# A change to a kernel

A Trainium2 kernel in raw Bass. Each change is traced through the code before it is run; then its result is given, and at the end why.

## The inputs

From the reference program:

~~~python
kernel_name = 'mk_xattn_seq_d4_seqx_r8_1d9a0a'
~~~

The reference program's inputs, by name, type and shape:

~~~text
x: float32 [16, 128, 256]
ctx_2048: float32 [16, 128, 256]
mask_1x1xSxS2_fc1: float32 [1, 1, 128, 128]
mask_Bx1xSxS2_ff1: float32 [16, 1, 128, 128]
L0_xattn_ln1_s: float32 [256]
L0_xattn_ln1_b: float32 [256]
L0_xattn_w_qkv: float32 [256, 768]
L0_xattn_b_qkv: float32 [768]
L0_xattn_w_ao: float32 [256, 256]
L0_xattn_b_ao: float32 [256]
L0_xattn_ln2_s: float32 [256]
L0_xattn_ln2_b: float32 [256]
L0_xattn_w_q: float32 [256, 256]
L0_xattn_b_q: float32 [256]
L0_xattn_w_kv: float32 [256, 512]
L0_xattn_b_kv: float32 [512]
L0_xattn_w_co: float32 [256, 256]
L0_xattn_b_co: float32 [256]
L0_xattn_ln3_s: float32 [256]
L0_xattn_ln3_b: float32 [256]
L0_xattn_w1: float32 [256, 1024]
L0_xattn_b1: float32 [1024]
L0_xattn_w2: float32 [1024, 256]
L0_xattn_b2: float32 [256]
L1_xattn_Wqkv0: float32 [3072, 128]
L1_xattn_Wqkv1: float32 [3072, 128]
L1_xattn_Winj0: float32 [3072, 128]
L1_xattn_Winj1: float32 [3072, 128]
L1_xattn_Wo: float32 [128, 1024]
L1_xattn_bo: float32 [128]
L1_xattn_r_w_bias: float32 [16, 64]
L2_xattn_Wq: float32 [16, 128]
L2_xattn_bq: float32 [16]
L2_xattn_Wk: float32 [16, 128]
L2_xattn_bk: float32 [16]
L2_xattn_Wv: float32 [128, 128]
L2_xattn_bv: float32 [128]
L3_xattn_theta_w: float32 [64, 128]
L3_xattn_theta_b: float32 [64]
L3_xattn_phi_w: float32 [64, 128]
L3_xattn_phi_b: float32 [64]
L3_xattn_g_w: float32 [64, 128]
L3_xattn_g_b: float32 [64]
L3_xattn_w_w: float32 [128, 64]
L3_xattn_w_b: float32 [128]
L3_xattn_bn_gamma: float32 [128]
L3_xattn_bn_beta: float32 [128]
L3_xattn_bn_mean: float32 [128]
L3_xattn_bn_var: float32 [128]
~~~

## The kernel

This version passes the check below. Parts that the changes do not touch are left out, as marked.

~~~python
from contextlib import ExitStack
import numpy as np
import concourse.bass as bass
from concourse import mybir
F32 = mybir.dt.float32
F32R = mybir.dt.float32r
ALU = mybir.AluOpType
ACT = mybir.ActivationFunctionType
AX = mybir.AxisListType
P = 128
B = 16
D = 256
G = 4
# ... lines 14 to 16 left out
QUAD = 4
F0 = 1024
H1, HD1 = 16, 64
NQ = H1 * HD1
BANK = 512
class Event:
    def __init__(self, ctx, nc, name, per, unit=1, credit=1):
        self.sem = ctx.enter_context(nc.semaphore(name))
        self.per, self.unit, self.credit = per * unit, unit, credit
    def at(self, i, k=0):
        return self.sem, (i + 1) * self.per + (k + 1) * self.unit
class Banks:
# ... lines 29 to 35 left out
    def psum(self, name):
        return self.banks[self.place[name][0]]
    def free(self, name, i):
        j, k = self.place[name]
        return self.out_ev[j].at(i, k - 1)
    def full(self, name, i):
        j, k = self.place[name]
        return self.full_ev[j].at(i, k)
    def out(self, name, i):
        j, k = self.place[name]
        return self.out_ev[j].at(i, k)
    def fills(self, name):
        return self.full_ev[self.place[name][0]].sem
    def reads(self, name):
        return self.out_ev[self.place[name][0]].sem
# ... lines 51 to 57 left out
ROWS = {n: k * D for k, n in enumerate(("bv0", "bao", "bcv", "bco", "b2", "bvpg"))}
def program(nc, x, ctx_in, ctxT, smask, cmask, cols_in, rows_in, wqkv_in, wao_in, wq_in, wkv_in, wco_in,
            w1_in, w2_in, wz_in, wi_in, wo_in, wqk2_in, wvpg_in, theta_in, ww_in, out, dbg=None, phases="ABC"):
    with ExitStack() as ctx:
        def sb(name, shape, c=ctx):
            return c.enter_context(nc.sbuf_tensor(name, shape, F32))
        psum = ctx.enter_context(nc.psum_tensor("psum", [P, 8, BANK], F32))
        xs = sb("xs", [P, B, D])
        ident = sb("ident", [P, P])
        mean_w = sb("mean_w", [P, P])
# ... lines 68 to 73 left out
        def col(name, k=0, n=1, p=P):
            at = COLS[name][0] + k
            return cols[0:p, at:at + n]
# ... lines 77 to 93 left out
def layer0(nc, v):
    (psum, xs, ident, mean_w, cols, half_neg, col) = (v[n] for n in (
        "psum", "xs", "ident", "mean_w", "cols", "half_neg", "col"))
    (l1_weights_in, wz0_raw, wz1_raw, wi0_raw) = (v[n] for n in ("l1_weights_in", "wz0_raw", "wz1_raw", "wi0_raw"))
    NB = 2
    TOK = NB * P
    R0 = B // NB
    U = NB * H0 // QUAD
    STEPS = 2 * U
    RE, RT, RK = 4, 2, 4
    L_E, L_T, L_P, L_V, LEAD_K = 1, 3, 4, 5, 2
    PAIR_ROWS = 2 * HD0
    with ExitStack() as ctx:
        def sb(name, shape):
            return ctx.enter_context(nc.sbuf_tensor(name, shape, F32))
        def sem(name):
            return ctx.enter_context(nc.semaphore(name))
        events = []
        def event(name, per, unit=1, credit=1):
            e = Event(ctx, nc, name, per, unit, credit)
            events.append(e)
            return e
        rows = sb("rows", [P, len(ROWS) * D])
# ... lines 117 to 156 left out
        turn_bank = psum[:, 2, :]
        pv_bank = psum[:, 3, :]
# ... lines 159 to 201 left out
        def pair(j, g, off):
# ... lines 203 to 214 left out
        def at(event, j, g, s):
            w = unit(j, g, s)
            return event.at(w[3], w[4]) if w else None
# ... lines 218 to 271 left out
        def _(pool):
# ... lines 273 to 286 left out
            def inverse_std(i, k):
                pool.wait_ge(*mean_var_done[k].at(i))
                pool.tensor_tensor(var_eps[:, k, :], mean_var[:, k, :, 1], eps[:, :], ALU.add)\
                    .then_inc(var_eps_done[k].sem, 1)
                pool.wait_ge(*var_eps_done[k].at(i))
                pool.tensor_tensor(rstd[:, k, :], var_eps[:, k, :], half_neg[:, 0:NB], ALU.pow)\
                    .then_inc(rstd_done[k].sem, 1)
# ... lines 294 to 315 left out
            def body(j, g):
# ... lines 317 to 338 left out
        def _(pe):
# ... lines 340 to 343 left out
            def full(name, ins):
                ins.then_inc(banks_of(name).fills(name), 1)
# ... lines 346 to 408 left out
            def turn(ri, n):
                pe.wait_ge(*probs_done.at(ri, n))
                pe.wait_ge(*probsT_done.at(ri, n - 1))
                for h in range(QUAD):
                    last = nc.tensor.transpose(turn_bank[:, h * P:(h + 1) * P],
                                               ring_e[:, n % RE, h * P:(h + 1) * P], ident[:, :])
                last.then_inc(turned.sem, 1)
            def times_v(a, i, u, ri, n):
                b, quad = divmod(u, QUAD)
                half, q = divmod(quad, 2)
                pe.wait_ge(*probsT_done.at(ri, n))
                if u == 0:
                    pe.wait_ge(*(middle.out("cv", i) if a else entry.out("v", i)))
                if q == 0:
                    pe.wait_ge(*heads_out.at(ri, n // 2 - 1))
                for j in range(QUAD):
                    at = (2 * j + q) * PAIR_ROWS
                    last = nc.tensor.matmul(pv_bank[j * PAIR_ROWS:(j + 1) * PAIR_ROWS, 0:P],
                                            vm[a][:, b, half, at:at + PAIR_ROWS],
                                            ring_t[:, n % RT, j * P:(j + 1) * P], start=q == 0, stop=q == 1)
                last.then_inc(pv_done.sem, 1)
            def body(j, g):
# ... lines 431 to 453 left out
        def _(act):
# ... lines 455 to 475 left out
            def work(name, i, j, g):
                scale = HD0 ** -0.5
                if name[0] == "T":
                    k = int(name[1])
                    act.wait_ge(*(entry.full("v", i - 1), middle.full("cq", i - 1), post.full("f3", i - 1))[k])
# ... lines 481 to 498 left out
            def copy_turned(ri, n):
                act.wait_ge(*turned.at(ri, n))
                act.wait_ge(*pv_done.at(ri, n - RT))
                nc.scalar.copy(ring_t[:, n % RT, :], turn_bank).then_inc(probsT_done.sem, 1)
            def copy_heads(a, i, u, ri, n):
                b, quad = divmod(u, QUAD)
                if u == 1:
                    act.wait_ge(*(post.full("co", i - 1) if a else middle.full("o", i - 1)))
                act.wait_ge(*pv_done.at(ri, n))
                nc.scalar.copy(oT[a][:, quad // 2, b * P:(b + 1) * P], pv_bank[:, 0:P]).then_inc(heads_out.sem, 1)
            def body(j, g):
# ... lines 510 to 527 left out
        def _(dve):
# ... lines 529 to 544 left out
            def spread_values(i, name, a, bias, j, g):
                banks = banks_of(name)
                dve.wait_ge(*banks.full(name, i))
                wait_unit(dve, pv_done, j, g, U - 1 if a else -1)
                for b in range(NB):
                    dst = vm[a][:, b, :, :].rearrange("p c (j t w) -> p (c j) t w", t=4, w=HD0)[:, :, 0:4:3, :]
                    last = nc.vector.tensor_tensor(
                        dst, banks.psum(name)[:, b * D:(b + 1) * D].rearrange("p (j t w) -> p j t w", t=2, w=HD0),
                        row(bias).rearrange("p (j t w) -> p j t w", t=2, w=HD0), ALU.add)
                last.then_inc(banks.reads(name), 1)
            def add_product(i, name, dst, src, k):
                banks = banks_of(name)
                dve.wait_ge(*banks.full(name, i))
                dve.wait_ge(*residual_biased[k].at(i))
                dve.wait_ge(*residual_biased[k + 1].at(i - 1))
                nc.vector.tensor_tensor(dst[:, :, :].rearrange("p b d -> p (b d)"), banks.psum(name),
                                        src[:, :, :].rearrange("p b d -> p (b d)"), ALU.add)\
                    .then_inc(banks.reads(name), 1)
                dve.wait_ge(*banks.out(name, i))
                statistics(i, k + 1, dst)
            def polynomial(i, f):
                t, h = ring_g[:, f % 2, :], ring_h[:, f % 2, :]
                dve.wait_ge(*post.out(f"f{f}", i))
                nc.vector.tensor_scalar(t, t, 0.044715, 1.0, ALU.mult, ALU.add).then_inc(h_poly.sem, 1)
                dve.wait_ge(*h_poly.at(i, f))
                nc.vector.tensor_tensor(t, t, h, ALU.mult).then_inc(h_arg.sem, 1)
            def gated(i, f):
                if f == 0:
                    dve.wait_ge(*post.full("y1", i - 1))
                dve.wait_ge(*h_tanh.at(i, f))
                nc.vector.scalar_tensor_tensor(
                    out=hid[:, 2 * f:2 * f + 2, :].rearrange("p m t -> p (m t)"), in0=ring_g[:, f % 2, :],
                    scalar=1.0, in1=ring_h[:, f % 2, :], op0=ALU.add, op1=ALU.mult).then_inc(h_gate.sem, 1)
            def output(i, b):
                name = f"y{b}"
                dve.wait_ge(*post.full(name, i))
                if b == 0:
                    dve.wait_ge(*residual_biased[2].at(i))
                nc.vector.scalar_tensor_tensor(out=xs[:, bass.ds(i * NB + b, 1), :].rearrange("p a d -> p (a d)"),
                                               in0=post.psum(name)[:, 0:D], scalar=0.5, in1=x_mlp[:, b, :],
                                               op0=ALU.mult, op1=ALU.add).then_inc(post.reads(name), 1)
# ... lines 586 to 598 left out
            def softmax_step(j, g, s):
                now, before = unit(j, g, s), unit(j, g, s - L_E)
                if now:
                    a, _, u, ri, n = now
                    e = ring_e[:, n % RE, :].rearrange("p (h k) -> p h k", h=QUAD)
                    mul, add = ((m[:, u // QUAD, :] if a else m[:, :]).unsqueeze(1).broadcast_to([P, QUAD, P])
# ... lines 605 to 608 left out
                    dve.wait_ge(*turned.at(ri, n - RE))
# ... lines 610 to 615 left out
                if now:
                    dve.wait_ge(*scores_mul.at(ri, n))
                    nc.vector.tensor_tensor(e, e, add, ALU.add).then_inc(scores_add.sem, 1)
# ... lines 619 to 621 left out
            def body(j, g):
                i0, i1, i2 = (pair(j, g, -k) for k in range(3))
                for s in range(STEPS):
# ... lines 625 to 650 left out
                    if s == 8 and i1 is not None:
                        normalise(i1, 1, x_1, middle.full("T1", i1 - 1))
                    if s == 10 and i1 is not None:
                        dve.wait_ge(*cross_mask_in.at(i1))
                        nc.vector.tensor_scalar(cross_add[:, :, :], cross_mul[:, :, :], -1.0, 10000.0,
                                                ALU.add, ALU.mult).then_inc(cross_add_made.sem, 1)
                    if s == 15 and i2 is not None:
                        normalise(i2, 2, x_2, post.full("T2", i2 - 1))
            bodies(dve, body)
def layer1(nc, v):
    (sb_, psum, xs, ident, mean_w, half_neg, col) = (v[n] for n in (
        "sb", "psum", "xs", "ident", "mean_w", "half_neg", "col"))
    (l1_weights_in, wz0_raw, wz1_raw, wi0_raw, wzl0, wzl1, wil0) = (v[n] for n in (
        "l1_weights_in", "wz0_raw", "wz1_raw", "wi0_raw", "wzl0", "wzl1", "wil0"))
    NB = 2
    R1 = B // NB
# ... lines 667 to 674 stand in the diff
        def sem(name):
            return ctx.enter_context(nc.semaphore(name))
        events = []
        def event(name, per, unit=1):
            e = Event(ctx, nc, "l1_" + name, per, unit)
            events.append(e)
            return e
        def place(name, shape):
            with nc.sbuf_tensor(name + "_raw", shape, F32) as raw:
                pass
            return raw, sb(name, shape, F32R)
        wi1_raw, wil1 = place("wil1", [P, 3 * NQ])
        wo_raw, wol = place("wol", [P, PAIRS, P])
        wz = [[sb(f"wzh{c}", [P, 3 * NQ], F32R) for c in range(2)], [wzl0, wzl1]]
        wi = [[sb(f"wih{c}", [P, 3 * NQ], F32R) for c in range(2)], [wil0, wil1]]
# ... lines 690 to 700 stand in the diff
        var_eps = sb("l1_var_eps", [P, 4])
# ... lines 702 to 710 stand in the diff
                                     (wi[0][0], wi[1][0], wi0_raw), (wi[0][1], wi[1][1], wi1_raw))]
        wo_hi, wo_lo, wo_in_place = (w[:, :, :].rearrange("p h o -> p (h o)") for w in (*wo, wo_raw))
# ... lines 713 to 738 stand in the diff
        diagonal = event("diagonal", 1)
        def fills(i, t, last):
            found = []
            for n in FILLS[t]:
                if n[-1] != "+":
                    found.append((n, i))
# ... lines 745 to 756 stand in the diff
            with eng.Fori(1, R1 - 1) as i:
                body(i, first=False, last=False)
            body(R1 - 1, first=False, last=True)
            tail(R1)
        block = ctx.enter_context(nc.Block())
        @block.sync
        def _(sp):
            for e in events:
                sp.nop().then_inc(e.sem, e.per)
            def load_u(i):
                sp.dma_start(ub[:, :, :], v["ctx_in"].rearrange("b p d -> p b d")[:, bass.ds(i * NB, NB), :])\
                    .then_inc(u_in.sem, 16)
            load_u(0)
            for h in range(2):
                sp.dma_start(wi1_raw[:, h * HALF:(h + 1) * HALF],
# ... lines 772 to 780 stand in the diff
                pool.wait_ge(*z_inv_done.at(i, 2 * t + h))
                e = prob[:, t % RE, h, :].rearrange("p (t c) -> p t c", t=2)
                pool.tensor_tensor(e, e, z_inv[:, t % RE, h, :].unsqueeze(2).broadcast_to([P, 2, D]), ALU.mult)\
                    .then_inc(probs_done.sem, 1)
            def inverse_std(i, name):
                pool.wait_ge(*work.out(name, i))
                pool.tensor_tensor(rstd[:, :], var_eps[:, :], half_neg[:, 0:4], ALU.pow).then_inc(rstd_done.sem, 1)
            def body(i, first, last):
                for t in range(STEPS):
                    for h in range(2):
                        norm(i, t, h)
# ... lines 792 to 798 stand in the diff
        @block.tensor
        def _(pe):
            mm = nc.tensor.matmul
            def project(i, name):
                ps = work.psum(name)
                pe.wait_ge(*work.free(name, i))
                pe.wait_ge(*zu_lo.at(i, 1))
                for c in range(2):
                    o = ps[:, c * D:(c + 1) * D]
                    for s, w in enumerate((wz, wi)):
                        for wp, xp in ((0, 0), (0, 1), (1, 0)):
                            flags = {"start": (s, wp, xp) == (0, 0, 0), "stop": (s, wp, xp) == (1, 1, 0)}
                            if name[0] in "qk":
                                at = "qk".index(name[0]) * NQ + int(name[1]) * P
                                last = mm(o, w[wp][c][:, at:at + P],
                                          zu[xp][:, s, c, :, :].rearrange("p b l -> p (b l)"), **flags)
                            else:
                                at = 2 * NQ + int(name[1]) * D
                                last = mm(o, zu[xp][:, s, c, int(name[3]), :], w[wp][c][:, at:at + D], **flags)
                last.then_inc(work.fills(name), 1)
            def scores(i, t):
                pair, b = divmod(t, NB)
                if b == 0:
                    pe.wait_ge(*work.out(f"q{pair}", i))
                    pe.wait_ge(*work.out(f"k{pair}", i))
                pe.wait_ge(*exp_done.at(i, 2 * t - 1))
                for qt in range(2):
                    for h in range(2):
                        rows = slice(h * HD1, (h + 1) * HD1)
                        last = mm(score_bank[h][:, qt * D:(qt + 1) * D], q[rows, pair % 2, qt, b, :],
# ... lines 829 to 868 stand in the diff
                pe.wait_ge(*work.free(name, i))
                pe.wait_ge(*squared.at(i))
                for j in range(4):
                    last = mm(work.psum(name)[:, j:j + 1], ysq[:, j // 2, j % 2 * P:(j % 2 + 1) * P],
                              mean_w[:, 0:1], start=True, stop=True)
                last.then_inc(work.fills(name), 1)
            def spread(i, name, b):
                pe.wait_ge(*work.free(name, i))
                pe.wait_ge(*diagonal.at(i))
                for j in range(2):
                    last = mm(work.psum(name)[:, j * P:(j + 1) * P], mean_w[:, :],
                              diag[:, 2 * b + j, :], start=True, stop=True)
                last.then_inc(work.fills(name), 1)
            def body(i, first, last):
                for t in range(STEPS):
# ... lines 884 to 914 stand in the diff
            rounds(pe, body, tail)
        @block.scalar
        def _(act):
            def exponentials(i, t, h):
                act.wait_ge(*max_done.at(i, 2 * t + h))
                act.wait_ge(*turned.at(i, 2 * (t - RE) + h))
                for qt in range(2):
                    last = nc.scalar.activation(prob[:, t % RE, h, qt * D:(qt + 1) * D],
                                                score_bank[h][:, qt * D:(qt + 1) * D], ACT.Exp,
# ... lines 924 to 941 stand in the diff
                    nc.scalar.activation(tile_of(name), work.psum(name), ACT.Identity, scale=SCALE)\
                        .then_inc(work.reads(name), 1)
            def round_z(i):
                if not isinstance(i, int) or i > 0:
                    act.wait_ge(*work.full("v3b1", i - 1))
                nc.scalar.copy(zu[0][:, 0, :, :, :], xs[:, bass.ds(i * NB, NB), :].rearrange(
                    "p b (c l) -> p c b l", c=2)).then_inc(zu_hi.sem, 1)
            def round_u(i):
                act.wait_ge(*u_in.at(i))
                nc.scalar.copy(zu[0][:, 1, :, :, :], ub[:, :, :].rearrange("p b (c l) -> p c b l", c=2))\
                    .then_inc(zu_hi.sem, 1)
            def body(i, first, last):
# ... lines 954 to 971 stand in the diff
            act.wait_ge(l1_weights_in, 48)
            for n, (hi, lo, raw) in enumerate(parts):
                if n % 4 == 3:
                    act.wait_ge(wi_in, 16 * (n // 4 + 1))
# ... lines 976 to 982 stand in the diff
            rounds(act, body, tail)
        @block.vector
        def _(dve):
            def maxima(i, t, h):
                dve.wait_ge(*scores_done.at(i, 2 * t + h))
                nc.vector.tensor_reduce(neg_max[:, t % RE, h, :], score_bank[h].rearrange("p (t c) -> p t c", t=2),
                                        AX.X, ALU.max, negate=True).then_inc(max_done.sem, 1)
            def inverse_sums(i, t, h):
# ... lines 991 to 1008 stand in the diff
                nc.vector.tensor_tensor(zu[1][:, 0, :, :, :], z, zu[0][:, 0, :, :, :].bitcast(F32), ALU.subtract)\
                    .then_inc(zu_lo.sem, 1)
            def rest_u(i):
# ... lines 1012 to 1025 stand in the diff
                nc.vector.tensor_tensor(yy, yy, work.psum(name), ALU.subtract).then_inc(work.reads(name), 1)
                dve.wait_ge(*work.out(name, i))
                nc.vector.tensor_tensor(ysq[:, :, :], y[:, :, :], y[:, :, :], ALU.mult).then_inc(squared.sem, 1)
            def read_variance(i, name):
                dve.wait_ge(*work.full(name, i))
                nc.vector.tensor_scalar(var_eps[:, :], work.psum(name)[:, 0:4], EPS, None, ALU.add)\
                    .then_inc(work.reads(name), 1)
            def make_diagonal(i):
                dve.wait_ge(*rstd_done.at(i))
                for j in range(4):
                    last = nc.vector.tensor_scalar(diag[:, j, :], ident[:, :], rstd[:, j:j + 1], float(P),
                                                   ALU.mult, ALU.mult)
                last.then_inc(diagonal.sem, 1)
            def output(i, name, b, first=False):
                dve.wait_ge(*work.full(name, i))
                ps = work.psum(name)[:, 0:D]
                to = y[:, b, :] if first else xs[:, bass.ds((i - 1) * NB + b, 1), :].rearrange("p a d -> p (a d)")
                nc.vector.tensor_tensor(to, y[:, b, :], ps, ALU.mult).then_inc(work.reads(name), 1)
            def body(i, first, last):
                for t in range(STEPS):
# ... lines 1046 to 1061 stand in the diff
                    if t == T_DIAG:
# ... lines 1063 to 1070 stand in the diff
                            read_variance(r, name)
# ... lines 1072 to 1093 stand in the diff
    DK = 16
    CI = 64
    RE, RT = 4, 2
    with ExitStack() as ctx:
        def sb(name, shape, dt=F32):
            return ctx.enter_context(nc.sbuf_tensor(name, shape, dt))
        def sem(name):
            return ctx.enter_context(nc.semaphore(name))
        events = []
        def event(name, per, unit=1):
            e = Event(ctx, nc, "l2_" + name, per, unit)
            events.append(e)
            return e
# ... lines 1107 to 1114 left out
        q2 = sb("q2", [P, G, D])
        k2 = sb("k2", [P, G, D])
# ... lines 1117 to 1120 left out
        prob = sb("l2_prob", [P, RE, BANK])
        pT = sb("l2_pT", [P, RT, BANK])
# ... lines 1123 to 1128 left out
        turn_bank = [psum[:, 2 + j, :] for j in range(2)]
        pv_bank = [psum[:, 4 + j, 0:D] for j in range(2)]
        names = ["q0", "q1", "k0", "k1"] + [f"w{b}" for b in range(G)] + ["g", "h", "t0", "t1", "y0", "y1"]
        work = Banks(ctx, nc, "l2_work", names, [psum[:, 6 + j, :] for j in range(2)])
# ... lines 1133 to 1139 left out
        probs_done = event("probs_done", G)
        turned = event("turned", G)
        probsT_done = event("probsT_done", G)
        pv_done = event("pv_done", G)
# ... lines 1144 to 1153 left out
        def _(sp):
            for e in events:
                sp.nop().then_inc(e.sem, e.per)
# ... lines 1157 to 1170 left out
            with sp.Fori(1, ROUNDS) as i:
                sp.wait_ge(*work.full("w3", i - 1))
# ... lines 1173 to 1177 left out
        def _(pool):
            pool.memset(q2[:, :, :], 0.0).then_inc(zeroed, 1)
            pool.memset(k2[:, :, :], 0.0).then_inc(zeroed, 1)
            pool.memset(gT[:, :, :], 0.0).then_inc(zeroed, 1)
            pool.tensor_scalar(bn[:, 0:1], col("bn_var"), EPS, None, ALU.add).then_inc(bn_step, 1)
            pool.tensor_tensor(bn[:, 3:4], col("w_b"), col("bn_mean"), ALU.subtract).then_inc(bn_step, 1)
# ... lines 1184 to 1186 left out
            pool.tensor_tensor(bn[:, 2:3], bn[:, 1:2], col("gamma"), ALU.mult).then_inc(bn_step, 1)
# ... lines 1188 to 1190 left out
            pool.tensor_tensor(bn[:, 3:4], bn[:, 3:4], col("beta"), ALU.add).then_inc(bn_step, 1)
        @block.tensor
        def _(pe):
            mm = nc.tensor.matmul
            def bank(name, i):
                pe.wait_ge(*work.free(name, i))
# ... lines 1197 to 1199 left out
            with pe.Fori(0, ROUNDS) as i:
                pe.wait_ge(*x_copied.at(i))
                for m in range(2):
                    mm(bank(f"q{m}", i)[0:DK, :], wqk[:, 0:DK], two(xg, m), start=True, stop=True)\
                        .then_inc(work.fills(f"q{m}"), 1)
                pe.wait_ge(*ctx_in.at(i))
                for m in range(2):
                    mm(bank(f"k{m}", i)[0:DK, :], wqk[:, DK:2 * DK], two(cg, m), start=True, stop=True)\
                        .then_inc(work.fills(f"k{m}"), 1)
                for b in range(G):
# ... lines 1210 to 1213 left out
                    last.then_inc(work.fills(f"w{b}"), 1)
                pe.wait_ge(*work.out("k0", i))
                pe.wait_ge(*work.out("k1", i))
# ... lines 1217 to 1222 left out
                def turn(b):
                    pe.wait_ge(*probs_done.at(i, b))
                    pe.wait_ge(*probsT_done.at(i, b - 2))
                    for qt in range(2):
                        for kt in range(2):
                            last = nc.tensor.transpose(turn_bank[b % 2][:, kt * D + qt * P:kt * D + (qt + 1) * P],
                                                       prob[:, b % RE, qt * D + kt * P:qt * D + (kt + 1) * P],
                                                       ident[:, :])
                    last.then_inc(turned.sem, 1)
                def times_v(b):
                    pe.wait_ge(*probsT_done.at(i, b))
                    pe.wait_ge(*x2_done.at(i, b - 2))
                    for kt in range(2):
                        last = mm(pv_bank[b % 2], vpg[:, b, kt, 0:P], pT[:, b % RT, kt * D:(kt + 1) * D],
                                  start=kt == 0, stop=kt == 1)
                    last.then_inc(pv_done.sem, 1)
# ... lines 1239 to 1247 left out
                last.then_inc(work.fills("g"), 1)
# ... lines 1249 to 1256 left out
                last.then_inc(work.fills("h"), 1)
# ... lines 1258 to 1262 left out
                mm(bank("t0", i)[0:CI, :], wtheta[:, :], two(x2, 0), start=True, stop=True)\
                    .then_inc(work.fills("t0"), 1)
                times_v(3)
                pe.wait_ge(*x2_done.at(i, 3))
                mm(bank("t1", i)[0:CI, :], wtheta[:, :], two(x2, 1), start=True, stop=True)\
                    .then_inc(work.fills("t1"), 1)
                pe.wait_ge(*work.out("h", i))
                for m in range(2):
# ... lines 1271 to 1275 left out
                    last.then_inc(work.fills(f"y{m}"), 1)
        @block.scalar
        def _(act):
            act.wait_ge(zeroed, 3)
            with act.Fori(0, ROUNDS) as i:
                act.wait_ge(*x2_done.at(i - 1, G - 1))
                nc.scalar.copy(xg[:, :, :], xs[:, bass.ds(i * G, G), :]).then_inc(x_copied.sem, 1)
                for name, t, bias in (("q", q2, "bq2"), ("k", k2, "bk2")):
                    for m in range(2):
                        act.wait_ge(*work.full(f"{name}{m}", i))
# ... lines 1286 to 1319 left out
        def _(dve):
            dve.wait_ge(weights_in, 80)
            dve.wait_ge(bn_step, 6)
            with dve.Fori(0, ROUNDS) as i:
# ... lines 1324 to 1328 left out
                def values(b):
# ... lines 1330 to 1365 left out
def layout(inputs):
# ... lines 1367 to 1374 left out
    for name, (at, n) in COLS.items():
# ... lines 1376 to 1379 left out
    rows = np.concatenate([L0("b_qkv")[2 * D:], L0("b_ao"), L0("b_kv")[D:], L0("b_co"), L0("b2"),
# ... lines 1381 to 1406 left out
~~~

## The check

Each version is built for the chip and then run in the instruction-level simulator with its race detector on. The run must end, and the outputs must be finite and agree with the reference within bounds. A version can fail by a data race, a semaphore race, a deadlock, NaN or inf, wrong values, a read of memory that it has not written, or a refusal by the build. The simulator fills memory that was never written with NaN and refuses most reads of bytes that still belong to an earlier tile. The race detector takes semaphore waits and drains, with what follows from them, as order. Queue order serves between TensorE's matmuls and transposes, except in the row-tile case below; on another engine it does not order a compute instruction's write after an earlier compute instruction's read, whatever the distance. It also counts as data races, when nothing orders them, two engines on one PSUM bank and 32-partition quadrant, reads included; two matmuls from different row tiles of one tiling mode into one bank and quadrant; and two Pool instructions in which different Q7 cores both read or both write the same 16 partitions, the cores being counted from each operand's start partition. A wait on an engine's compute instruction covers its earlier compute instructions. Most reads of SBUF or PSUM bytes last written under another tensor's name are refused, padding included.

## Change 1, to the kernel above

~~~diff
--- before.py
+++ after.py
@@ -667,8 +667,12 @@
     PAIRS = H1 // 2
     STEPS = PAIRS * NB
     RE = 2
-    L_T, L_V, L_W = 1, 2, 4
+    L_T, L_V = 1, 2
     SCALE = HD1 ** -0.5
+    SQ = 32
+    QUARTERS, KEYS = P // SQ, D // SQ
+    RV = 4
+    values = nc.dram_tensor("l1_values", (H1 // 4 * NB, D, 4 * HD1), F32).ap()
     with ExitStack() as ctx:
         def sb(name, shape, dt=F32):
             return ctx.enter_context(nc.sbuf_tensor(name, shape, dt))
@@ -690,11 +694,12 @@
         wo = [sb("woh", [P, PAIRS, P], F32R), wol]
         zu = [sb(f"zu{p}", [P, 2, 2, NB, P], F32R) for p in ("h", "l")]
         q, k = (sb(n, [P, 2, 2, NB, P]) for n in ("l1_q", "l1_k"))
-        vs = sb("vs", [P, 2, NB, 2, 4 * HD1])
+        vs = sb("vs", [P, 2, 4 * HD1])
+        vr = sb("vr", [P, RV, KEYS, 2 * HD1])
         prob = sb("prob", [P, RE, 2, BANK])
         pT = sb("pT", [P, 2, BANK])
-        aT = [sb(f"aT{p}", [P, 2, NB, D], F32R) for p in ("h", "l")]
-        ub, y, ysq = (sb(f"l1_{n}", [P, NB, D]) for n in ("ub", "y", "ysq"))
+        aT = [sb(f"aT{p}", [P, 4, NB, D], F32R) for p in ("h", "l")]
+        ub, y, ysq, part = (sb(f"l1_{n}", [P, NB, D]) for n in ("ub", "y", "ysq", "part"))
         neg_max = sb("l1_neg_max", [P, RE, 2, 2])
         z_sum = sb("l1_z_sum", [P, RE, 2, 2])
         z_inv = sb("l1_z_inv", [P, RE, 2, 2])
@@ -702,9 +707,8 @@
         rstd = sb("l1_rstd", [P, 4])
         diag = ysq[:, :, :].rearrange("p b (h c) -> p (b h) c", h=2)
         score_bank = [psum[:, j, :] for j in range(2)]
-        turn_bank = [psum[:, 2 + j, :] for j in range(2)]
-        pv_bank = psum[:, 4, 0:D]
-        wo_bank = psum[:, 7, :]
+        pv_banks = [psum[:, 2 + a, 0:2 * SQ] for a in range(QUARTERS)]
+        heads = psum[:, 2:2 + QUARTERS, 0:2 * SQ].rearrange("p a (t r) -> p a t r", t=2)
         HALF = 3 * NQ // 2
         parts = [tuple(w[:, h * HALF:(h + 1) * HALF] for w in (hi, lo, raw)) for h in range(2)
                  for hi, lo, raw in ((wz[0][0], wz[1][0], wz0_raw), (wz[0][1], wz[1][1], wz1_raw),
@@ -713,26 +717,25 @@
         wi_in, wo_in = sem("l1_wi_in"), sem("l1_wo_in")
         hi_made, lo_made, wo_hi_made, wo_lo_made = (sem(n) for n in (
             "weights_hi_made", "weights_lo_made", "wo_hi_made", "wo_lo_made"))
-        FILLS = [("q1", "k1"), ("v0b1", "q2"), ("k2",), ("v1b0", "q3"), ("k3", "v1b1"), ("q4", "mean"), ("k4",),
-                 ("v2b0", "q5", "var"), ("k5",), ("v2b1", "q6"), ("k6", "v3b0"), ("q7", "k7"), ("v3b1", "inv0"),
-                 ("inv1",), ("q0+", "k0+"), ("v0b0+",)]
-        T_Y, T_CENTRE, T_READ, T_DIAG, T_ZU = 2, 6, 8, 9, 13
+        FILLS = [("q1", "k1"), ("v0b1", "q2"), ("o3", "k2"), ("v1b0", "q3"), ("k3", "v1b1"), ("q4", "mean"),
+                 ("k4", "o0"), ("v2b0", "q5", "var"), ("k5",), ("v2b1", "q6"), ("o1", "k6"), ("v3b0", "q7"),
+                 ("k7", "v3b1", "inv0"), ("inv1",), ("o2", "q0+"), ("k0+", "v0b0+")]
+        T_READ, T_DIAG, T_ZU = 8, 9, 13
         AHEAD = ["q0", "k0", "v0b0"]
         names = AHEAD + [n for fills in FILLS for n in fills if n[-1] != "+"]
         made = [n for n in names if n[0] in "qkv" and n != "var"]
-        work = Banks(ctx, nc, "l1_work", names, [psum[:, 5 + j, :] for j in range(2)])
+        work = Banks(ctx, nc, "l1_work", names, [psum[:, 6 + j, :] for j in range(2)])
         events += work.full_ev + work.out_ev
         u_in = event("u_in", 1, 16)
         zu_hi = event("zu_hi", 2)
         zu_lo = event("zu_lo", 2)
         scores_done, max_done, exp_done, z_inv_done, probs_done, turned = (event(n, 2 * STEPS) for n in (
             "scores_done", "max_done", "exp_done", "z_inv_done", "probs_done", "turned"))
-        copied = [event(f"pT{h}_copied", STEPS) for h in range(2)]
+        values_out = event("values_out", H1 // 4 * NB, 16)
+        spread_in = [event(f"values_spread{j}", STEPS // RV, 16 * QUARTERS) for j in range(RV)]
         pv_done = event("pv_done", STEPS)
         aT_hi = event("aT_hi", STEPS)
         aT_lo = event("aT_lo", STEPS)
-        wo_done = event("wo_done", PAIRS)
-        y_done = event("y_done", 1)
         centred = event("centred", 1)
         squared = event("squared", 1)
         rstd_done = event("rstd_done", 1)
@@ -745,12 +748,15 @@
                 elif not last:
                     found.append((n[:-1], i + 1))
             return found
+        def in_order(w, t):
+            pair, b = divmod(t % STEPS, NB)
+            return w[:, pair % 4, b, :].rearrange("p (t a r) -> p a t r", t=2, r=SQ)
         def is_made(name):
             return name in made
         def tile_of(name):
             slot = int(name[1]) % 2
             if name[0] == "v":
-                return vs[:, slot, int(name[3]), :, :].rearrange("p c f -> p (c f)")
+                return vs[:, :, :].rearrange("p c f -> p (c f)")
             return (q if name[0] == "q" else k)[:, slot, :, :, :].rearrange("p c b l -> p (c b l)")
         def rounds(eng, body, tail):
             body(0, first=True, last=False)
@@ -772,9 +778,37 @@
                              v["wi_in"][P:2 * P, h * HALF:(h + 1) * HALF]).then_inc(wi_in, 16)
                 sp.wait_ge(wi_in, 16 * (h + 1))
             sp.dma_start(wo_raw[:, :, :], v["wo_in"].rearrange("(h r) o -> r h o", r=P)).then_inc(wo_in, 16)
-            with sp.Fori(1, R1) as i:
-                sp.wait_ge(*zu_lo.at(i - 1, 1))
-                load_u(i)
+            def save_values(i, g, b):
+                tile = g * NB + b
+                sp.wait_ge(*work.out(f"v{g}b{b}", i))
+                for t in (4 * g + b, 4 * g + NB + b):
+                    sp.wait_ge(*spread_in[t % RV].at(i - 1, t // RV))
+                sp.dma_start(values[tile].rearrange("(c p) f -> p c f", p=P), vs[:, :, :])\
+                    .then_inc(values_out.sem, 16)
+            def spread_values(i, t):
+                pair, b = divmod(t, NB)
+                tile = pair // 2 * NB + b
+                sp.wait_ge(*values_out.at(i, tile))
+                sp.wait_ge(*pv_done.at(i, t - RV))
+                at = pair % 2 * 2 * HD1
+                src = values[tile][:, at:at + 2 * HD1].rearrange("(c s) f -> s c f", s=SQ)
+                for a in range(QUARTERS):
+                    sp.dma_start(vr[a * SQ:(a + 1) * SQ, t % RV, :, :], src).then_inc(spread_in[t % RV].sem, 16)
+            def body(i, last):
+                for g in range(H1 // 4):
+                    for t in range(4 * g, 4 * g + 4):
+                        if t % 4 < NB:
+                            save_values(i, g, t % 4)
+                        spread_values(i, t)
+                    if g == 2 and not last:
+                        sp.wait_ge(*zu_lo.at(i, 1))
+                        load_u(i + 1)
+            with sp.Fori(0, R1 - 1) as i:
+                body(i, False)
+            body(R1 - 1, True)
+            sp.wait_ge(*values_out.at(R1 - 1, H1 // 4 * NB - 1))
+            for t in range(STEPS - RV, STEPS):
+                sp.wait_ge(*spread_in[t % RV].at(R1 - 1, t // RV))
         @block.gpsimd
         def _(pool):
             def norm(i, t, h):
@@ -792,7 +826,7 @@
                     if t == T_READ:
                         inverse_std(i, "var")
             def tail(i):
-                inverse_std(i, "k0")
+                inverse_std(i, "v0b0")
             pool.wait_ge(wo_hi_made, 1)
             pool.tensor_tensor(wo_lo, wo_in_place, wo_hi.bitcast(F32), ALU.subtract).then_inc(wo_lo_made, 1)
             rounds(pool, body, tail)
@@ -829,40 +863,33 @@
                                   k[rows, pair % 2, :, b, :], start=True, stop=True)
                         if qt == 1:
                             last.then_inc(scores_done.sem, 1)
-            def turn(i, t):
+            def times_v(i, t):
                 for h in range(2):
-                    pe.wait_ge(*probs_done.at(i, 2 * t + h))
-                    pe.wait_ge(*copied[h].at(i, t - 1))
-                    for qt in range(2):
-                        for kt in range(2):
-                            last = nc.tensor.transpose(turn_bank[h][:, kt * D + qt * P:kt * D + (qt + 1) * P],
-                                                       prob[:, t % RE, h, qt * D + kt * P:qt * D + (kt + 1) * P],
-                                                       ident[:, :])
-                    last.then_inc(turned.sem, 1)
-            def times_v(i, t):
-                pair, b = divmod(t, NB)
-                if t % 4 < 2:
-                    pe.wait_ge(*work.out(f"v{pair // 2}b{b}", i))
-                for h in range(2):
-                    pe.wait_ge(*copied[h].at(i, t))
+                    pe.wait_ge(*turned.at(i, 2 * t + h))
+                pe.wait_ge(*spread_in[t % RV].at(i, t // RV))
                 pe.wait_ge(*aT_lo.at(i, t - 1))
-                for kt in range(2):
-                    for h in range(2):
-                        at = (2 * (pair % 2) + h) * HD1
-                        last = mm(pv_bank[h * HD1:(h + 1) * HD1, :], vs[:, pair // 2 % 2, b, kt, at:at + HD1],
-                                  pT[:, h, kt * D:(kt + 1) * D], start=kt == 0, stop=kt == 1)
+                for c in range(KEYS):
+                    for a in range(QUARTERS):
+                        rows = slice(a * SQ, (a + 1) * SQ)
+                        for h in range(2):
+                            last = mm(pv_banks[a][h * HD1:(h + 1) * HD1, :],
+                                      vr[rows, t % RV, c, h * HD1:(h + 1) * HD1],
+                                      pT[rows, h, :].rearrange("p (t c r) -> p t c r", t=2, r=SQ)[:, :, c, :],
+                                      start=c == 0, stop=c == KEYS - 1)
                 last.then_inc(pv_done.sem, 1)
-            def times_wo(i, pair):
-                pe.wait_ge(*aT_lo.at(i, NB * pair + NB - 1))
-                if pair == 0:
-                    pe.wait_ge(*y_done.at(i))
-                for wp, ap in ((0, 0), (0, 1), (1, 0)):
-                    last = mm(wo_bank, wo[wp][:, pair, :], aT[ap][:, pair % 2, :, :].rearrange("p b d -> p (b d)"),
-                              start=(pair, wp, ap) == (0, 0, 0), stop=(pair, wp, ap) == (PAIRS - 1, 1, 0))
-                last.then_inc(wo_done.sem, 1)
-            def mean(i, name):
+            def times_wo(i, name, m):
+                slots = (0, 1) if m % 2 == 0 else (2, 3)
                 pe.wait_ge(*work.free(name, i))
-                pe.wait_ge(*y_done.at(i))
+                pe.wait_ge(*aT_lo.at(i - 1 if m == 3 else i, 4 * m + 3))
+                for slot in slots:
+                    for wp, ap in ((0, 0), (0, 1), (1, 0)):
+                        last = mm(work.psum(name), wo[wp][:, 2 * m + slot % 2, :],
+                                  aT[ap][:, slot, :, :].rearrange("p b d -> p (b d)"),
+                                  start=(slot, wp, ap) == (slots[0], 0, 0), stop=(slot, wp, ap) == (slots[1], 1, 0))
+                last.then_inc(work.fills(name), 1)
+            def mean(i, name, product):
+                pe.wait_ge(*work.free(name, i))
+                pe.wait_ge(*work.out(product, i))
                 mm(work.psum(name), mean_w[:, :], y[:, :, :].rearrange("p b d -> p (b d)"),
                    start=True, stop=True).then_inc(work.fills(name), 1)
             def variance(i, name):
@@ -884,31 +911,29 @@
                     scores(i, t)
                     if t >= L_V or not first:
                         times_v(i, t - L_V)
-                    if t >= L_T or not first:
-                        turn(i, t - L_T)
-                    if first and t == L_W:
-                        pe.wait_ge(wo_lo_made, 1)
-                    if t % 2 == 0 and (t >= L_W or not first):
-                        times_wo(i, (t - L_W) // 2) if t >= L_W else times_wo(i - 1, (t - L_W) // 2 + PAIRS)
                     for name, r in fills(i, t, last):
                         if is_made(name):
                             project(r, name)
+                        elif name == "o3" and first:
+                            pe.nop().then_inc(work.fills(name), 1)
+                        elif name[0] == "o":
+                            if first and name == "o0":
+                                pe.wait_ge(wo_lo_made, 1)
+                            times_wo(r, name, int(name[1]))
                         elif name == "mean":
-                            mean(r, name)
+                            mean(r, name, "o3")
                         elif name == "var":
                             variance(r, name)
                         else:
                             spread(r, name, int(name[3]))
             def tail(i):
                 times_v(i - 1, STEPS - 2)
-                turn(i - 1, STEPS - 1)
-                times_wo(i - 1, PAIRS - 2)
                 times_v(i - 1, STEPS - 1)
-                times_wo(i - 1, PAIRS - 1)
-                mean(i, "q0")
-                variance(i, "k0")
-                spread(i, "v0b0", 0)
-                spread(i, "q1", 1)
+                times_wo(i, "q0", 3)
+                mean(i, "k0", "q0")
+                variance(i, "v0b0")
+                spread(i, "q1", 0)
+                spread(i, "k1", 1)
             for name in AHEAD:
                 pe.wait_ge(lo_made, len(parts) // 2 if name in ("q0", "k0") else len(parts))
                 project(0, name)
@@ -924,18 +949,20 @@
                                                 bias=neg_max[:, t % RE, h, qt:qt + 1],
                                                 accum_out=z_sum[:, t % RE, h, qt:qt + 1])
                 last.then_inc(exp_done.sem, 1)
-            def copy_turned(i, t):
-                act.wait_ge(*turned.at(i, 2 * t))
-                act.wait_ge(*pv_done.at(i, t - 1))
-                nc.scalar.copy(pT[:, 0, :], turn_bank[0]).then_inc(copied[0].sem, 1)
             def round_heads(i, t):
                 pair, b = divmod(t, NB)
                 act.wait_ge(*pv_done.at(i, t))
-                act.wait_ge(*wo_done.at(i, pair - 2))
-                nc.scalar.copy(aT[0][:, pair % 2, b, :], pv_bank).then_inc(aT_hi.sem, 1)
+                if t % 4 == 0:
+                    name, r = (("o2", i - 1), ("o3", i), ("o0", i), ("o1", i))[pair // 2]
+                    act.wait_ge(*work.full(name, r))
+                nc.scalar.copy(in_order(aT[0], t), heads).then_inc(aT_hi.sem, 1)
             def place_work(i, name):
                 act.wait_ge(*work.full(name, i))
-                if name[0] == "q":
+                if name[0] == "v":
+                    g, b = int(name[1]), int(name[3])
+                    act.wait_ge(*values_out.at(i, g * NB + b - 1))
+                    nc.scalar.copy(tile_of(name), work.psum(name)).then_inc(work.reads(name), 1)
+                elif name[0] == "q":
                     nc.scalar.activation(tile_of(name), work.psum(name), ACT.Identity,
                                          bias=col("rwb", int(name[1]))).then_inc(work.reads(name), 1)
                 else:
@@ -954,18 +981,15 @@
                 for t in range(STEPS):
                     exponentials(i, t, 0)
                     exponentials(i, t, 1)
-                    if t >= L_T or not first:
-                        copy_turned(i, t - L_T)
                     if t >= L_V or not first:
                         round_heads(i, t - L_V)
                     if t == T_ZU and not last:
                         round_z(i + 1)
                         round_u(i + 1)
                     for name, r in fills(i, t, last):
-                        if is_made(name) and name[0] in "qk":
+                        if is_made(name):
                             place_work(r, name)
             def tail(i):
-                copy_turned(i - 1, STEPS - 1)
                 round_heads(i - 1, STEPS - 2)
                 round_heads(i - 1, STEPS - 1)
             round_z(0)
@@ -976,7 +1000,7 @@
                 nc.scalar.copy(hi, raw).then_inc(hi_made, 1)
                 if n == 3:
                     round_u(0)
-            for name in AHEAD[:2]:
+            for name in AHEAD:
                 place_work(0, name)
             act.wait_ge(wo_in, 16)
             nc.scalar.copy(wo_hi, wo_in_place).then_inc(wo_hi_made, 1)
@@ -991,18 +1015,14 @@
                 dve.wait_ge(*exp_done.at(i, 2 * t + h))
                 dve.wait_ge(*probs_done.at(i, 2 * (t - RE) + h))
                 nc.vector.reciprocal(z_inv[:, t % RE, h, :], z_sum[:, t % RE, h, :]).then_inc(z_inv_done.sem, 1)
-            def copy_turned(i, t):
-                dve.wait_ge(*turned.at(i, 2 * t + 1))
+            def turn(i, t, h):
+                dve.wait_ge(*probs_done.at(i, 2 * t + h))
                 dve.wait_ge(*pv_done.at(i, t - 1))
-                nc.vector.tensor_copy(pT[:, 1, :], turn_bank[1]).then_inc(copied[1].sem, 1)
+                nc.vector.transpose(pT[:, h, :], prob[:, t % RE, h, :]).then_inc(turned.sem, 1)
             def rest_heads(i, t):
-                pair, b = divmod(t, NB)
                 dve.wait_ge(*aT_hi.at(i, t))
-                nc.vector.tensor_tensor(aT[1][:, pair % 2, b, :], pv_bank, aT[0][:, pair % 2, b, :].bitcast(F32),
+                nc.vector.tensor_tensor(in_order(aT[1], t), heads, in_order(aT[0], t).bitcast(F32),
                                         ALU.subtract).then_inc(aT_lo.sem, 1)
-            def place_values(i, name):
-                dve.wait_ge(*work.full(name, i))
-                nc.vector.tensor_copy(tile_of(name), work.psum(name)).then_inc(work.reads(name), 1)
             def rest_z(i):
                 dve.wait_ge(*zu_hi.at(i, 0))
                 z = xs[:, bass.ds(i * NB, NB), :].rearrange("p b (c l) -> p c b l", c=2)
@@ -1012,14 +1032,17 @@
                 dve.wait_ge(*zu_hi.at(i, 1))
                 nc.vector.tensor_tensor(zu[1][:, 1, :, :, :], ub[:, :, :].rearrange("p b (c l) -> p c b l", c=2),
                                         zu[0][:, 1, :, :, :].bitcast(F32), ALU.subtract).then_inc(zu_lo.sem, 1)
-            def residual(i):
-                dve.wait_ge(*wo_done.at(i - 1, PAIRS - 1))
-                for b in range(NB):
-                    last = nc.vector.scalar_tensor_tensor(
-                        out=y[:, b, :], in0=wo_bank[:, b * D:(b + 1) * D], scalar=col("bo"),
-                        in1=xs[:, bass.ds((i - 1) * NB + b, 1), :].rearrange("p a d -> p (a d)"),
-                        op0=ALU.add, op1=ALU.add)
-                last.then_inc(y_done.sem, 1)
+            def add_product(i, name, m):
+                dve.wait_ge(*work.full(name, i))
+                if m > 0:
+                    dve.wait_ge(*work.out(f"o{m - 1}", i - 1 if m == 3 else i))
+                o = work.psum(name).rearrange("p (b d) -> p b d", b=NB)
+                if m == 0:
+                    ins = nc.vector.scalar_tensor_tensor(out=part[:, :, :], in0=o, scalar=col("bo"),
+                                                         in1=xs[:, bass.ds(i * NB, NB), :], op0=ALU.add, op1=ALU.add)
+                else:
+                    ins = nc.vector.tensor_tensor(y[:, :, :] if m == 3 else part[:, :, :], o, part[:, :, :], ALU.add)
+                ins.then_inc(work.reads(name), 1)
             def centre(i, name):
                 dve.wait_ge(*work.full(name, i))
                 yy = y[:, :, :].rearrange("p b d -> p (b d)")
@@ -1046,16 +1069,12 @@
                     maxima(i, t, 0)
                     maxima(i, t, 1)
                     if t >= L_T or not first:
-                        copy_turned(i, t - L_T)
+                        turn(i, t - L_T, 0)
+                        turn(i, t - L_T, 1)
                     inverse_sums(i, t, 0)
                     inverse_sums(i, t, 1)
                     if t >= L_V or not first:
                         rest_heads(i, t - L_V)
-                    if t == T_Y:
-                        if first:
-                            nc.vector.memset(y[:, :, :], 0.0).then_inc(y_done.sem, 1)
-                        else:
-                            residual(i)
                     if t == T_ZU and not last:
                         rest_z(i + 1)
                         rest_u(i + 1)
@@ -1063,8 +1082,12 @@
                         make_diagonal(i)
                     for name, r in fills(i, t, last):
                         if is_made(name):
-                            if name[0] == "v":
-                                place_values(r, name)
+                            continue
+                        if name == "o3" and first:
+                            dve.wait_ge(*work.full(name, i))
+                            nc.vector.memset(y[:, :, :], 0.0).then_inc(work.reads(name), 1)
+                        elif name[0] == "o":
+                            add_product(r, name, int(name[1]))
                         elif name == "mean":
                             centre(r, name)
                         elif name == "var":
@@ -1072,22 +1095,22 @@
                         else:
                             output(r, name, int(name[3]), first)
             def tail(i):
-                copy_turned(i - 1, STEPS - 1)
+                turn(i - 1, STEPS - 1, 0)
+                turn(i - 1, STEPS - 1, 1)
                 rest_heads(i - 1, STEPS - 2)
                 rest_heads(i - 1, STEPS - 1)
-                residual(i)
-                centre(i, "q0")
-                read_variance(i, "k0")
+                add_product(i, "q0", 3)
+                centre(i, "k0")
+                read_variance(i, "v0b0")
                 make_diagonal(i)
-                output(i, "v0b0", 0)
-                output(i, "q1", 1)
+                output(i, "q1", 0)
+                output(i, "k1", 1)
             rest_z(0)
             for n, (hi, lo, raw) in enumerate(parts):
                 dve.wait_ge(hi_made, n + 1)
                 nc.vector.tensor_tensor(lo, raw, hi.bitcast(F32), ALU.subtract).then_inc(lo_made, 1)
                 if n == 3:
                     rest_u(0)
-            place_values(0, "v0b0")
             rounds(dve, body, tail)
 def layers23(nc, v):
     (psum, xs, ident, half_neg, col) = (v[n] for n in ("psum", "xs", "ident", "half_neg", "col"))
~~~

### Trace

1. Hunks in order.
- Constants: `SQ=32`, `QUARTERS=4`, `KEYS=8`, `RV=4`, DRAM `values` of shape (8,256,256).
- SBUF: `vs` shrinks to [P,2,256]; `vr` [P,4,8,128] and `part` are new; `aT` gets 4 slots.
- PSUM: `pv_banks` are banks 2..5, columns 0:64; `heads` views them; `turn_bank` and `wo_bank` go.
- `FILLS` gains o0..o3; work banks move to 6,7; events `values_out` (per 128) and `spread_in[j]` (per 256, unit 64) come; `copied`, `wo_done`, `y_done` go.
- `in_order` is new; `tile_of` for v gives the single `vs`.
- SP: `save_values`, `spread_values`, new loop.
- Pool tail reads "v0b0".
- PE: `turn` removed; `times_v` uses 32-row tiles; `times_wo` fills work banks; `mean` waits on a product; body and tail follow.
- ACT: `copy_turned` removed; `round_heads` and `place_work` changed; v0b0 placed ahead.
- DVE: `turn` by `nc.vector.transpose`; `rest_heads`, `add_product`; body and tail follow.

2. Semaphore arithmetic. `at(i,k) = (i+1)*per + (k+1)*unit`, with `per` added at the start. `values_out.at(0,0) = 128+16 = 144`; `at(0,-1) = 128`, met at once. `spread_in[j].at(0,0) = 256+64 = 320`, after four DMAs of 16. `at(i-1, t//RV)` for i=0 is at most 256, met by the credit. Counts per round: 8 saves × 16 = 128; 4 spreads × 64 = 256 per slot. Both agree with `per`.

3. Can two DMA groups in flight meet one wait? The Trainium skill, DMA: Bandwidth & Descriptors, warns that DMAs in flight on one semaphore can fill each other's count. Save `tile+1` waits for `work.out(v…)`, whose copy waits on `values_out.at(i, g*NB+b-1)`, so one save is in flight at a time. Spread t waits `pv_done.at(i, t-RV)`, and that `times_v` waited on the full count of the slot. The four quarter DMAs are only awaited as a whole 64. `load_u(i+1)` follows `zu_lo.at(i,1)`. No ambiguous count remains.

4. `vs`, `values`, `vr`. ACT overwrites `vs` after the previous save completes; the save reads after `work.out`. The order of v names (v0b0, v0b1, v1b0, … v3b1) equals tile order 0..7. `values[tile]` is read by steps 4g+b and 4g+2+b, the two that `save_values` awaits from round i-1. Spread t waits `values_out.at(i,tile)`. `vr` slot t%4 is rewritten after `pv_done(t-4)`. For t=0 that is `at(i,-4)`, step 12 of round i-1, slot 0.

5. Deadlock between SP and PE? SP needs, before spread t, the v tile: v0b0 ahead (t=0), v0b1 filled at PE step 1 (spread 1, used by `times_v` at step 3), v1b0 at step 3 (spread 4, step 6), v1b1 step 4 (spread 5, step 7), v2b0 step 7 (step 10), v2b1 step 9 (step 11), v3b0 step 11 (step 14), v3b1 step 12 (step 15). ACT placing v1b0 at its step 3 needs save 1, which needs only ACT step 1. Placing v1b1 at step 4 needs save 2, which SP issues after spread 3 (`pv_done(-1)`, earlier). Placing v2b1 at step 9 needs save 4, after spread 7 (`pv_done(3)`, PE step 5). Placing v0b0+ at step 15 needs save 7, after spread 12 (`pv_done(8)`, step 10). Save (i+1,0) follows spread 15 (`pv_done(11)`). No cycle forms.

6. DVE/ACT/PE step order. DVE `turn(t-1)` at step t waits `probs_done(t-1)` and `pv_done(t-2)`; PE runs `times_v(t-2)` at step t after `scores(t)`, needing `turned(t-2)` from DVE step t-1 and `aT_lo(t-3)` from DVE step t-1. ACT `exponentials(t)` waits `turned(t-2)`, also step t-1. `pT` reuse is closed by `pv_done(t-1)`; `prob` reuse by `turned`. PSUM banks 2..5: PE, then ACT (`pv_done`), DVE (`aT_hi`), PE (`aT_lo(t-1)`), strictly chained. In round 0, `aT_lo.at(0,-1)=16` is the credit.

7. Row tiles. Row tile a writes only bank 2+a; h selects partitions 0:64 or 64:128, separate quadrants, each group starting at c=0. Different row tiles never share a bank, as the Trainium skill, PSUM — Partial Sum Buffer, demands. Change of tiling mode between `scores` (banks 0,1) and `times_v` touches other banks.

8. Values of the transpose. The Trainium skill, VectorE: DVE Perf Modes, states 32×32 blocks only. So `pT[32a+s, qt*256+32c+r] = prob[32a+r, qt*256+32c+s]`. `vr[32a+s, c, f] = values[32c+s, f]`, key 32c+s. The matmul gives `[f, (qt,r)]` for query qt*128+32a+r; `in_order` maps "(t a r)" to that column. `values` row c*128+p matches the key order of `k[..., :, b, :]`. Head offset `pair%2*128 + h*64` equals the old `at`.

9. `aT` slots. o_m reads pairs 2m, 2m+1, slots (0,1) or (2,3), and `wo` index `2m+slot%2`; m=1: pairs 2,3, slots 2,3, correct. Waits `aT_lo(4m+3)`: o0 at step 6 needs step 3 (DVE step 5); o1 at 10 needs 7; o2 at 14 needs 11; o3 at step 2 needs (i-1,15), done at DVE step 1. Overwrite: `round_heads(t=0)` waits o2(i-1); t=4 waits o3(i); t=8 o0; t=12 o1, each filled earlier (t=8 runs at ACT step 10, o0 at 6). Negative t: t=-2 has `-2%4=2`, no wait; `in_order` uses `t % STEPS` = 14, pair 7, slot 3. `aT[1]` follows through `aT_hi`. For i=0, `full("o2",-1)` lies within the credit.

10. `part` and `y`. o0 writes `part` from `xs[i]`, o1, o2 chain by `work.out(o{m-1})`, o3(i+1) writes `y`. Is o0's write ordered after o3's read of `part`? `centre` at DVE step 5 waits `full(mean)`, and `mean` waited `work.out("o3")`; this precedes step 6. Is o3's write of `y` ordered after `output(inv1, i-1)`? Positions in `names`: q0,k0,v0b0,q1,k1,v0b1,q2,o3 is index 7; with alternating banks (the `Banks` placement lines are left out) its `free` chain runs back through all earlier fills, and `add_product` waits `work.out("o2", i-1)`, a DVE instruction at step 14, after inv1 at step 13, which covers it. `xs[i-1]` is written at steps 12, 13 of round i, after o0(i-1) read it. `names` counts 3+2+2+2+2+2+2+2+3+1+2+2+2+3+1+1 = 32, even, and the tail names q0,k0,v0b0,q1,k1 follow o2 in order.

11. First round and tail. The PE `nop` for o3 skips `free`, but increments the fill count. Is it ordered with earlier increments of the same semaphore? With alternation, o3 (index 7) shares a bank with v0b1 (index 5), filled at step 1 by a matmul with `then_inc`. Between them PE waits in step 2: `scores` (`exp_done(3)`), `times_v(0)` (`turned`, spread 0, `aT_lo`). `exp_done.at(0,3)` is ACT step 1's second exponential, issued before `place_work(v0b1)`, so nothing observes v0b1's fill. `project(q2)` waits `free(q2)`, that is out(k1), on the other bank. The nop is a sequencer instruction and may fire before earlier matmuls complete. ACT's wait `full(v0b1)` can then be met by the nop's increment instead of the matmul's. In practice `scores(2)` needs only `exp_done(3)`, which ACT signals before reaching that wait, and `times_v(0)` needs `turned(0,0..1)`, DVE step 1, no later. So the nop's increment is unordered with v0b1's increment and with ACT's wait; DVE's memset then increments `reads` of that bank, also unordered with ACT's increment for v0b1, since DVE's `full(o3)` wait does not cover ACT's copy.

12. Tail: `add_product(R1,"q0",3)` waits o2(7); `mean` waits `out("q0")`; Pool reads after "v0b0". Space: `vs` loses 6 KiB; `vr` adds 16, `aT` 8, `part` 2, net 20 KiB; the total cannot be formed.

13. Weighing. Indices, DMA counts and bank chains close. The first-round o3 stand-in lacks `work.free`: `out(v0b1)` awaited by SP's save can be met by DVE's memset increment, and `full(v0b1)` by the nop. A semaphore race in round 0 is forecast; the space growth is a lesser risk.

Verdict before the run: it fails with a semaphore race (chance of passing: 22 in 100).

### Result

The version failed with a semaphore race.

~~~text
SemaphoreRace: PE (I-4933) increments semaphore 170:l1_work_bank1_full from 19 to 20 and is not ordered after Activation (I-9659)'s wait for it >= 19, which can be met by PE (I-4843) (incremented it to 19) and also by this update: on hardware the wait may pass after either.
~~~

## Trying a fix

Step 11 found this: I-4933 is likely the round-0 `o3` stand-in `pe.nop()`, raising `l1_work_bank1_full` to 20 before Activation's `full("v0b1")` wait for 19 is known to have passed. A repair needs the `work.free` wait that every other fill makes.

~~~diff
--- before.py
+++ after.py
@@ -916,4 +916,5 @@
                             project(r, name)
                         elif name == "o3" and first:
+                            pe.wait_ge(*work.free(name, i))
                             pe.nop().then_inc(work.fills(name), 1)
                         elif name[0] == "o":
~~~

With alternating banks, `free("o3", 0)` asks for v0b1's out count, which ACT raises only after its wait for 19. The nop, and through `full("o3")` the DVE memset, then follow that copy. ACT's copy needs only save 0, so no cycle arises and no count changes. The left-out `Banks` lines and a second fault that the early stop hid are the remaining risks; both look small beside the exact match. Chance of passing: 84 in 100.

The patched version passed the check.

The pass confirms that the added `work.free` wait is enough, with the `nop` left in place; it was not run on a chip. A repair did not need this very wait: any wait that orders the nop after ACT's wait, or after v0b1's last matmul, removes the reported race. ACT's copy also waits for v0b1's fill, not for save 0 alone, but PE issues that fill earlier, so there is still no cycle. The patch cures the fault: the increment comes only after ACT's copy of v0b1. It gives up only PE's freedom to run past that copy in round 0. The other printed fills of these banks already wait this way. That the banks alternate is still a reading of left-out lines, though the counts fit.

## Why change 1 failed

The rule behind the message: an increment that could meet a wait has to be ordered after that wait or after the increments that the wait counted. A nop on the sequencer gives neither by itself: it may fire while earlier matmuls are still in flight. Before the change, the printed fills came from matmuls behind `work.free`, with no such nop.

Harm on a chip is unsettled. An early increment would let ACT copy a half-filled bank. However, 12+4+64 = 80 matmuls lie between the two increments, against TensorE's 64-deep queue, so the window is likely closed.

The trace in hindsight. Step 11 decided it, naming the nop, v0b1's fill and ACT's wait.

Its second claim is false: the memset's increment is "also unordered with ACT's increment for v0b1". At step 2 DVE runs `inverse_sums(i, 2, 0)` before the memset. That call waits on `exp_done.at(0, 4)`, issued after ACT's copy of v0b1, and so covers the copy. Step 13's "`out(v0b1)` awaited by SP's save can be met by DVE's memset increment" falls with it. The patched version keeps the memset unchanged. Step 11's "`scores(2)` needs only `exp_done(3)`" is also false: at t=2 `scores` waits for `work.out` of q1 and k1 as well. ACT signals both in its step 0, before v0b1's copy, so the forecast stands.

Steps 10 and 11 assumed alternating banks from left-out lines, and the values 19 and 20 fit that. The doubt of step 13 over the space growth is settled: the build accepted it.

To carry over. When a first-round stand-in replaces a real fill on a shared bank counter, check that it keeps the real fill's wait for the previous tenant's read-out. A nop may raise the count once something orders it after the earlier wait on that count, or after the increments which that wait counted; the `work.free` wait is one way to do so.
